# A change to a kernel

A Trainium2 kernel in Tile for eight cores. Each change is traced through the code before it is run; then its result is given, and at the end why.

## The inputs

From the reference program:

~~~python
kernel_name = 'mk_metaformer_d2_conv_nchw256_c907f2'
~~~

The reference program's inputs, by name, type and shape, before any split over the cores:

~~~text
x: bfloat16 [1, 256, 64, 64]
L0_conv_w_qkv: bfloat16 [768, 256]
L0_conv_w_proj: bfloat16 [256, 256]
L0_conv_temperature: bfloat16 [8, 1, 1]
L0_ffn_router_w: bfloat16 [8, 256]
L0_ffn_w1: bfloat16 [8, 256, 256]
L0_ffn_b1: bfloat16 [8, 256]
L0_ffn_w2: bfloat16 [8, 256, 256]
L0_ffn_b2: bfloat16 [8, 256]
L1_conv_theta_w: bfloat16 [128, 256]
L1_conv_theta_b: bfloat16 [128]
L1_conv_phi_w: bfloat16 [128, 256]
L1_conv_phi_b: bfloat16 [128]
L1_conv_g_w: bfloat16 [128, 256]
L1_conv_g_b: bfloat16 [128]
L1_conv_wz_w: bfloat16 [256, 128]
L1_conv_wz_b: bfloat16 [256]
L1_ffn_Wg: bfloat16 [256, 8]
L1_ffn_bg: bfloat16 [8]
L1_ffn_W1: bfloat16 [8, 256, 1024]
L1_ffn_b1: bfloat16 [8, 1024]
L1_ffn_W2: bfloat16 [8, 1024, 256]
L1_ffn_b2: bfloat16 [8, 256]
~~~

## The kernel

This version passes the check below. Parts that the changes do not touch are left out, as marked.

~~~python
import math
import concourse.bass as bass
import concourse.tile as tile
from concourse import mybir
from concourse.kernels.custom_comms.mesh import tile_mesh_allgather_device, tile_mesh_alltoall_device
F32 = mybir.dt.float32
BF = mybir.dt.bfloat16
ACT = mybir.ActivationFunctionType
ALU = mybir.AluOpType
AX = mybir.AxisListType
LOGIT_CAP = 32.0
GROUPS = [list(range(8))]
def input_shard_spec():
    return {"x": (None, None, ("core_a", "core_b", "hbm"), None)}
def kernel(tc, ins, outs):
    nc = tc.nc
    out = outs[0]
    xd = ins["x"][:, :, :, :].rearrange("a (k p) h w -> p (a k) (h w)", p=128)
    from contextlib import ExitStack
    with ExitStack() as es, ExitStack() as pa:
        const = es.enter_context(tc.sbuf_pool(name="const", bufs=1))
        wpool = es.enter_context(tc.sbuf_pool(name="wts", bufs=1))
# ... lines 23 to 30 left out
        xown = kq.tile([128, 2, 512], BF, name="xown")
        nc.sync.dma_start(out=xown[:], in_=xd)
        wq_n = st_.tile([128, 6, 256], BF, name="wq_n")
        wsrc = ins["L0_conv_w_qkv"][:, :].rearrange("(j p) c -> p j c", p=128)
        nc.scalar.dma_start(out=wq_n[:, 0:4], in_=wsrc[:, 0:4])
        temp = const.tile([128, 8], BF, name="temp")
        nc.sync.dma_start(out=temp[:], in_=ins["L0_conv_temperature"][:, :, :].rearrange("h a b -> (a b) h").to_broadcast([128, 8]))
# ... lines 38 to 40 left out
        def nat(name, shape, src):
            t = wpool.tile(shape, BF, name=name)
            nc.sync.dma_start(out=t[:], in_=src)
            return t
        wp_n = nat("wp_n", [128, 2, 256], ins["L0_conv_w_proj"][:, :].rearrange("(j p) c -> p j c", p=128))
        rt_n = nat("rt_n", [8, 256], ins["L0_ffn_router_w"][:, :])
        th_n = nat("th_n", [128, 256], ins["L1_conv_theta_w"][:, :])
        ph_n = nat("ph_n", [128, 256], ins["L1_conv_phi_w"][:, :])
# ... lines 49 to 62 stand in the diff
        nc.gpsimd.affine_select(out=ident[:], in_=ident[:], compare_op=ALU.not_equal, fill=1.0, base=0,
                                pattern=[[-1, 128]], channel_multiplier=1)
        qm = [kq.tile([128, 4, 512], BF, name=f"qm{i}") for i in range(2)]
# ... lines 66 to 69 left out
        ones_row = const.tile([1, 128], BF, name="ones_row")
        nc.vector.memset(ones_row[:], 1.0)
# ... lines 72 to 80 left out
        identf = const.tile([128, 128], F32, name="identf")
        nc.gpsimd.tensor_copy(out=identf[:], in_=ident[:])
        tmx = const.tile([1, 2], F32, name="tmx")
        nc.gpsimd.tensor_tensor(out=tmx[:, 0:1], in0=temp[0:1, 0:1], in1=temp[0:1, 0:1], op=ALU.mult)
        for h in range(1, 8):
            nc.gpsimd.tensor_tensor(out=tmx[:, 1:2], in0=temp[0:1, h:h + 1], in1=temp[0:1, h:h + 1], op=ALU.mult)
# ... lines 87 to 90 left out
        projT = wpool.tile([128, 2, 256], BF, name="projT")
        routT = wpool.tile([128, 2, 8], F32, name="routT")
        thT_w = wpool.tile([128, 2, 128], BF, name="thT_w")
        phT_w = wpool.tile([128, 2, 128], BF, name="phT_w")
        gT_w = wpool.tile([128, 2, 128], BF, name="gT_w")
        wzT = wpool.tile([128, 256], BF, name="wzT")
        b1b = wpool.tile([128, 64], F32, name="b1b")
        b1a = wpool.tile([128, 16], F32, name="b1a")
        thbf = wpool.tile([128, 1], F32, name="thbf")
        phbf = wpool.tile([128, 1], F32, name="phbf")
        nc.gpsimd.tensor_copy(out=thbf[:], in_=thb[:])
# ... lines 102 to 107 stand in the diff
        wgx = wpool.tile([128, 2, 2, 8], BF, name="wgx")
# ... lines 109 to 115 stand in the diff
        sup = ExitStack()
        ups = sup.enter_context(tc.psum_pool(name="ups", bufs=1))
        def al_m(shape, dt):
# ... lines 119 to 134 left out
        def wmean(j, on_act):
            if on_act:
                nc.scalar.activation(out=junk[:], in_=wq_n[:, j], func=ACT.Copy, scale=1.0 / 256.0, accum_out=wsum[:, j:j + 1])
            else:
                nc.vector.tensor_reduce(out=wsum[:, j:j + 1], in_=wlate[:, j // 2] if j in (1, 3) else wq_n[:, j], axis=AX.X, op=ALU.add)
                nc.vector.tensor_scalar(out=wsum[:, j:j + 1], in0=wsum[:, j:j + 1], scalar1=1.0 / 256.0, scalar2=None, op0=ALU.mult)
        def wtrans(j, late=False):
# ... lines 142 to 145 left out
            pt = al_m(sh_, F32) if late else ups.tile(sh_, F32, name=wslot[j])
            for k in range(2):
                nc.tensor.matmul(out=pt[:, k], lhsT=wc[:, k * 128:(k + 1) * 128],
                                 rhs=identd[:].rearrange("p a b d -> p (a b d)") if j < 2 else ident[:], start=True, stop=True)
# ... lines 150 to 155 left out
            (nc.vector.tensor_copy if late else nc.scalar.copy)(out=dst, in_=pt[:])
# ... lines 157 to 229 left out
        def qk_gen(p):
            sq = prep.tile([128, 3, 256], BF, name="ksq")
            raw = prep.tile([128, 3, 256], BF, name="kraw")
            for i in range(3):
# ... lines 234 to 236 left out
                nc.vector.tensor_tensor(out=sq[:, i], in0=raw[:, i], in1=raw[:, i], op=ALU.mult)
# ... lines 238 to 260 left out
        def tr(dst, srcs, n=128):
            pt = al_m([128, len(srcs), n], BF)
            for i, s_ in enumerate(srcs):
                nc.tensor.transpose(out=pt[:, i], in_=s_, identity=ident[:n, :n])
            nc.vector.tensor_copy(out=dst, in_=pt[:])
        def late_weights():
            for j in range(2):
                tr(projT[:, :, j * 128:(j + 1) * 128], [wp_n[:, j, k * 128:(k + 1) * 128] for k in range(2)])
                yield True
            tr(routT[:], [rt_n[:, k * 128:(k + 1) * 128] for k in range(2)], n=8)
            yield True
            tr(b1a[:].unsqueeze(1), [b1a_n[:]], n=16)
# ... lines 273 to 282 stand in the diff
                tr(d[:], [s_[:, k * 128:(k + 1) * 128] for k in range(2)])
                yield True
            tr(wzT[:].rearrange("p (j c) -> p j c", j=2), [wz_n[:, j] for j in range(2)])
            yield True
            tr(b1b[:].unsqueeze(1), [b1b_n[:]], n=64)
            yield True
            cm = al_m([128, 8], F32)
            for k in range(2):
                nc.tensor.matmul(out=cm[:], lhsT=ones_sq[:], rhs=wg[:, k], start=(k == 0), stop=(k == 1))
            nc.vector.scalar_tensor_tensor(out=wgc[:], in0=cm[:].unsqueeze(1).to_broadcast([128, 2, 8]), scalar=-1.0 / 256.0, in1=wgf[:],
                                           op0=ALU.mult, op1=ALU.add)
# ... lines 294 to 302 left out
            nc.vector.tensor_copy(out=wzg[:, 0], in_=cw[:])
            nc.vector.tensor_tensor(out=wzg[:, 1], in0=cw[:], in1=wzg[:, 0], op=ALU.subtract)
        with tc.manual_schedule(engines={mybir.EngineType.PE, mybir.EngineType.Activation, mybir.EngineType.DVE}):
# ... lines 306 to 309 left out
            nc.vector.tensor_copy(out=identd[:], in_=ident[:].rearrange("p (a d) -> p a d", a=2).unsqueeze(2).to_broadcast([128, 2, 2, 64]))
            wmean(2, False)
            nc.scalar.activation(out=xsq[:], in_=xown[:], func=ACT.Square)
# ... lines 313 to 316 left out
            stat_mm(0, xown)
# ... lines 318 to 358 left out
            for t2 in range(2):
                vp = (ups if t2 else aps).tile([128, 2, 256], F32, name="uc" if t2 else "av")
                for i in range(2):
                    tb = t2 * 2 + i
# ... lines 363 to 365 left out
                for i in range(2):
                    tb = t2 * 2 + i
# ... lines 368 to 392 left out
        attn = [act.tile([128, 4, 64], BF, name=f"attn{p}") for p in range(4)]
        def gating(lg, cb, full, tanh):
# ... lines 395 to 405 left out
            else:
                nc.vector.tensor_tensor(out=d[:], in0=lgs[:], in1=m8[:, :, 0:1].to_broadcast([128, n, 8]), op=ALU.subtract)
            mk = bp.tile([128, n, 8], F32, name="mk")
            nc.vector.tensor_tensor(out=mk[:], in0=lgs[:], in1=m8[:, :, 1:2].to_broadcast([128, n, 8]), op=ALU.is_ge)
# ... lines 410 to 414 left out
            if tanh:
                nc.vector.tensor_scalar(out=ex[:], in0=ex[:], scalar1=0.5, scalar2=0.5, op0=ALU.mult, op1=ALU.add)
                if not full:
                    nc.vector.tensor_tensor(out=cb, in0=mk[:], in1=ex[:], op=ALU.mult)
                    return
            nc.vector.tensor_tensor(out=mk[:], in0=mk[:], in1=ex[:], op=ALU.mult)
# ... lines 421 to 424 left out
            else:
                z = bp.tile([128, n], F32, name="z")
                nc.vector.tensor_reduce(out=z[:], in_=ex[:], axis=AX.X, op=ALU.add)
                nc.vector.scalar_tensor_tensor(out=sm[:], in0=z[:], scalar=1e-12, in1=sm[:], op0=ALU.mult, op1=ALU.max)
            rs = bp.tile([128, n, 1], F32, name="rs")
            nc.vector.reciprocal(out=rs[:, :, 0], in_=sm[:])
            nc.vector.tensor_tensor(out=cb, in0=mk[:], in1=rs[:].to_broadcast([128, n, 8]), op=ALU.mult)
# ... lines 432 to 445 left out
        def run_to(g_, n):
            for _ in range(n):
                next(g_)
        def run(g_):
            for _ in g_:
# ... lines 451 to 459 stand in the diff
            ln_stats(x1[:], mv[:, 0])
            rs_ = bp.tile([128, 1, 1], F32, name="lnr")
            yield from ln_rstd(rs_[:], mv[:], 1e-5)
            th = bp.tile([128, 256], F32, name="th")
            nc.vector.tensor_scalar(out=th[:], in0=x1[:], scalar1=mv[:, 0, 0:1], scalar2=rs_[:, 0], op0=ALU.subtract, op1=ALU.mult)
            nc.gpsimd.tensor_tensor(out=x2[:, p], in0=x1[:], in1=th[:], op=ALU.add)
            yield True
            tp = al([128, 2, 128], F32)
            t32 = bp.tile([128, 2, 128], F32, name="t32")
            for k in range(2):
                nc.tensor.transpose(out=tp[:, k], in_=th[:, k * 128:(k + 1) * 128], identity=identf[:])
# ... lines 471 to 474 left out
            lg = al([128, 1, 8], F32)
            for k in range(2):
                nc.tensor.matmul(out=lg[:, 0], lhsT=t32[:, k], rhs=routT[:, k], start=(k == 0), stop=(k == 1))
            yield from gating(lg[:], cb0[:, p:p + 1], True, p == 3)
            yield
        def block_h(p, al, direct):
            for g in range(4 if direct else 8):
                n = 4 if direct else 2
                hp_ = al([128, n, 128], F32)
# ... lines 484 to 488 left out
                nc.vector.tensor_tensor(out=hpre[p][:, n * g:n * g + n], in0=hp_[:],
                                        in1=b1a[:, n * g:n * g + n].unsqueeze(2).to_broadcast([128, n, 128]), op=ALU.add)
                yield True
        def block_cb(p, al):
            cbx = bp.tile([128, 8, 128], BF, name="cbx")
            nc.vector.tensor_copy(out=cbx[:], in_=cb0[:, p].unsqueeze(2).to_broadcast([128, 8, 128]))
            yield True
            for q in range(4):
                cp = al([128, 2, 128], F32)
                for i in range(2):
# ... lines 499 to 506 stand in the diff
            yield from block_front(p, al_m)
            queue.append(block_h(p, al_m, False))
            queue.append(block_cb(p, al_m))
        def block_y(p, al, act_done):
# ... lines 511 to 514 left out
            for m in range(2):
                nc.vector.tensor_tensor(out=hv[:, :, m], in0=hv[:, :, m], in1=cbB[p][:], op=ALU.mult)
            y = al([128, 256], F32)
            nc.tensor.matmul(out=y[:], lhsT=cbT0[:, p], rhs=b2a[:], start=True, stop=False)
# ... lines 519 to 521 left out
        units = [(p, r, t2, hf, hh) for p in range(4) for r in range(8) for t2 in range(2) for hf in range(2) for hh in range(2)]
# ... lines 523 to 530 left out
        def emit_s(b):
            us = batches[b]
            s = sps.tile([128, 2, 512], F32, name="s")
            for x_, (p, r, t2, hf, hh) in enumerate(us):
                rg = 64 * hf + 32 * hh
                if r + t2 + rg == 0:
                    qmask(p)
                nc.tensor.matmul(out=s[:, x_], lhsT=kall[p][:, r, t2 * 128:(t2 + 1) * 128], rhs=qm[p % 2][:, rg // 32], start=True, stop=True)
            pt = pp.tile([128, 2, 512], BF, name="p")
            nc.scalar.activation(out=pt[:, 0:len(us)], in_=s[:, 0:len(us)], func=ACT.Exp)
            return pt
        def emit_av(b, pt):
            for x_, (p, r, t2, hf, hh) in enumerate(batches[b]):
                first = r + t2 + hf + hh == 0
                if first:
                    avs[0] = aps.tile([128, 2, 4, 33], F32, name="av")
                av = avs[0]
                last = r == 7 and t2 + hf == 2
                vv = vall[p][:, r].rearrange("p (t h d) -> p t h d", t=4, h=2)[:, hf * 2 + t2, hh]
                for qb in range(4):
                    nc.tensor.matmul(out=av[:, hh, qb], lhsT=pt[:, x_, qb * 128:(qb + 1) * 128], rhs=vv,
                                     start=(first and qb == 0), stop=last, skip_group_check=True)
                if last and hh == 1:
                    rc = bp.tile([128, 2, 4], F32, name="rc")
                    nc.vector.reciprocal(out=rc[:], in_=av[:, :, :, 32])
                    for h2 in range(2):
                        nc.vector.tensor_tensor(out=attn[p][:, :, h2 * 32:(h2 + 1) * 32], in0=av[:, h2, :, 0:32],
                                                in1=rc[:, h2].unsqueeze(2).to_broadcast([128, 4, 32]), op=ALU.mult)
                    if p < 3:
                        queue.append(block_in_attention(p))
        with tc.manual_schedule(engines={mybir.EngineType.PE, mybir.EngineType.Activation}):
            ptiles = {b: emit_s(b) for b in range(3)}
            for b in range(len(batches)):
                if b + 3 < len(batches):
# ... lines 565 to 576 left out
            while queue:
                run(queue.pop(0))
        def guarded_attention():
            for p in range(4):
                qmask(p)
                qp = qm[p % 2]
                av = aps.tile([128, 2, 4, 33], F32, name="av")
                for hh in range(2):
# ... lines 585 to 598 left out
                    for qb in range(4):
                        nc.tensor.matmul(out=np_[:, qb * 128:(qb + 1) * 128], lhsT=nmb[:, qb:qb + 1], rhs=ident[:], start=True, stop=True)
                    nc.vector.tensor_copy(out=nrow[:], in_=np_[:])
                    for u in range(32):
                        r, t2, hf = u // 4, (u // 2) % 2, u % 2
                        if hf == 0:
                            s = sps.tile([128, 2, 512], F32, name="s")
                            pt = pp.tile([128, 2, 512], BF, name="p")
                        nc.tensor.matmul(out=s[:, hf], lhsT=kall[p][:, r, t2 * 128:(t2 + 1) * 128], rhs=qp[:, 2 * hf + hh], start=True, stop=False)
                        nc.tensor.matmul(out=s[:, hf], lhsT=ones_row[:], rhs=nrow[:], start=False, stop=True)
                        if hf == 0:
                            continue
                        nc.scalar.activation(out=pt[:], in_=s[:], func=ACT.Exp)
                        vv = vall[p][:, r].rearrange("p (t h d) -> p t h d", t=4, h=2)
                        for hf in range(2):
                            for qb in range(4):
                                nc.tensor.matmul(out=av[:, hh, qb], lhsT=pt[:, hf, qb * 128:(qb + 1) * 128], rhs=vv[:, hf * 2 + t2, hh],
                                                 start=(hh == 0 and u == 1 and hf == 0 and qb == 0), stop=(u == 31 and hf == 1), skip_group_check=True)
                rc = bp.tile([128, 2, 4], F32, name="rc")
                nc.vector.reciprocal(out=rc[:], in_=av[:, :, :, 32])
                for h2 in range(2):
                    nc.vector.tensor_tensor(out=attn[p][:, :, h2 * 32:(h2 + 1) * 32], in0=av[:, h2, :, 0:32],
                                            in1=rc[:, h2].unsqueeze(2).to_broadcast([128, 4, 32]), op=ALU.mult)
                if p < 3:
                    for g_ in (block_front(p, al_m), block_h(p, al_m, False), block_cb(p, al_m)):
                        run(g_)
        need_max = nc.values_load(big[0:1, 0:1], min_val=0, max_val=1)
        with tc.If(need_max > 0):
            guarded_attention()
        pa.close()
        with ExitStack() as pb:
            ps = pb.enter_context(tc.psum_pool(name="ps", bufs=4))
            hp = pb.enter_context(tc.psum_pool(name="hp", bufs=4))
# ... lines 632 to 636 left out
            t1 = pb.enter_context(tc.sbuf_pool(name="t1", bufs=1))
            cbB.append(cv.tile([128, 8, 128], BF, name="cbB3"))
            hpre.append(cv.tile([128, 16, 128], BF, name="hpre3"))
            def al_p(shape, dt):
                return ps.tile(shape, dt, name="ps")
            def al_h(shape, dt):
                return hp.tile(shape, dt, name="h")
            def to_ch(dst, src, dt, idn, pool, also=None):
                for k in range(2):
                    pt = pool([128, 4, 2, 64], dt)
                    for p in range(4):
                        nc.tensor.transpose(out=pt[:, p].rearrange("p j i -> p (j i)"), in_=src[:, p, k * 128:(k + 1) * 128], identity=idn)
                    for i, d in enumerate([dst] if also is None else [dst, also]):
                        dv = d[:, k].rearrange("p (j b i) -> p j b i", j=2, b=4)
                        (nc.vector.tensor_copy if i == 0 else nc.scalar.copy)(out=dv, in_=pt[:].rearrange("p b j i -> p j b i"))
            mhalf = t1.tile([128, 1], F32, name="mhalf")
            nc.gpsimd.memset(mhalf[:], -0.5)
            iota = t1.tile([128, 1024], mybir.dt.float16, name="iota")
            tri = t1.tile([128, 128], BF, name="tri")
# ... lines 656 to 658 left out
            nc.gpsimd.affine_select(out=tri[:], in_=ones_sq[:], compare_op=ALU.is_gt, fill=0.0, base=0, pattern=[[1, 128]], channel_multiplier=-1)
            with tc.manual_schedule(engines={mybir.EngineType.Activation, mybir.EngineType.PE, mybir.EngineType.DVE}):
                for p in range(3):
                    nc.scalar.activation(out=hpre[p][:], in_=hpre[p][:], func=ACT.Gelu)
                def hmul(p, m):
                    hv = hpre[p][:].rearrange("p (e m) t -> p e m t", m=2)
                    nc.vector.tensor_tensor(out=hv[:, :, m], in0=hv[:, :, m], in1=cbB[p][:], op=ALU.mult)
                mv4 = t1.tile([128, 4, 2], F32, name="mv4")
                def warm(n):
                    wu = hp.tile([128, 512], F32, name="h")
                    for i in range(n):
                        nc.tensor.matmul(out=wu[:], lhsT=ident[:], rhs=w2b[:, 0, 0:2].rearrange("p a c -> p (a c)"), start=True, stop=True)
                def y_mm(p):
                    y = ps.tile([128, 256], F32, name="ps")
                    nc.tensor.matmul(out=y[:], lhsT=cbT0[:, p], rhs=b2a[:], start=True, stop=False)
# ... lines 674 to 680 left out
                def h3(g):
# ... lines 682 to 684 left out
                        for k in range(2):
                            nc.tensor.matmul(out=hp_[:, i], lhsT=w1a[:, em // 2, k, (em % 2) * 128:(em % 2 + 1) * 128], rhs=thT0[:, 3, k],
                                             start=(k == 0), stop=(k == 1))
# ... lines 688 to 696 stand in the diff
                x1 = bp.tile([128, 256], F32, name="x1")
                nc.vector.tensor_tensor(out=x1[:], in0=pr[:], in1=x0[:, 3], op=ALU.add)
                mv = bp.tile([128, 1, 2], F32, name="mv")
# ... lines 700 to 707 left out
                nc.vector.tensor_scalar(out=th3[:], in0=x1[:], scalar1=mv[:, 0, 0:1], scalar2=rs_[:], op0=ALU.subtract, op1=ALU.mult)
                nc.gpsimd.tensor_tensor(out=x2[:, 3], in0=x1[:], in1=th3[:], op=ALU.add)
                tp = al_p([128, 2, 128], F32)
                t32 = bp.tile([128, 2, 128], F32, name="t32")
                for k in range(2):
                    nc.tensor.transpose(out=tp[:, k], in_=th3[:, k * 128:(k + 1) * 128], identity=identf[:])
                nc.vector.tensor_copy(out=thT0[:, 3], in_=tp[:])
                nc.vector.tensor_copy(out=t32[:], in_=tp[:])
                lg = al_p([128, 1, 8], F32)
# ... lines 717 to 722 left out
                ga = gating(lg[:], cb0[:, 3:4], True, True)
                next(ga)
                hmul(2, 1)
                run(ga)
                cbx = bp.tile([128, 8, 128], BF, name="cbx")
                nc.vector.tensor_copy(out=cbx[:], in_=cb0[:, 3].unsqueeze(2).to_broadcast([128, 8, 128]))
# ... lines 729 to 731 left out
                y_add(1, y1)
                for q in range(2):
                    cp = al_p([128, 4, 128], F32)
# ... lines 735 to 742 stand in the diff
                y2 = y_mm(2)
                y3 = y_mm(3)
                tc.keep_in_program_order(nc.scalar.preload_act_table_set("natural_log_exp_and_others"))
                rs4 = t1.tile([128, 4, 1], F32, name="rs4")
                xhb = cv.tile([128, 4, 256], BF, name="xhb")
                xhT = cv.tile([128, 2, 512], BF, name="xhT")
                px = t1.tile([128, 2, 2, 2, 64], BF, name="px")
                xp = t1.tile([128, 2, 2, 2, 32], BF, name="xp")
# ... lines 751 to 753 left out
                def xh_a(h):
                    run(ln_rstd(rs4[:, 2 * h:2 * h + 2], mv4[:, 2 * h:2 * h + 2], 1e-6))
                def xh_b(h):
                    for p in (2 * h, 2 * h + 1):
                        nc.vector.tensor_scalar(out=xhb[:, p], in0=x2[:, p], scalar1=mv4[:, p, 0:1], scalar2=rs4[:, p], op0=ALU.subtract, op1=ALU.mult)
                def pool_half(h):
                    pts = [al_p([128, 2, 2, 64], BF) for _ in range(2)]
                    for k in range(2):
                        for i in range(2):
                            nc.tensor.transpose(out=pts[k][:, i].rearrange("p j i -> p (j i)"), in_=xhb[:, 2 * h + i, k * 128:(k + 1) * 128], identity=ident[:])
                    for k in range(2):
                        (nc.scalar.copy if k else nc.vector.tensor_copy)(
# ... lines 766 to 777 left out
                mine = t1.tile([128, 256], BF, name="mine")
                xpf = xp[:].rearrange("p k j h w -> p k (j h w)")
                pph = [ps.tile([128, 128], F32, name="ps") for _ in range(2)]
                for k in range(2):
                    nc.tensor.matmul(out=pph[0][:], lhsT=phT_w[:, k], rhs=xpf[:, k], start=(k == 0), stop=(k == 1))
                nc.scalar.activation(out=mine[:, 0:128], in_=pph[0][:], func=ACT.Identity, bias=phbf[:])
# ... lines 784 to 786 left out
                tsend = t1.tile([128, 8, 64], BF, name="tsend")
                for h in range(2):
                    tp = hp.tile([128, 256], F32, name="h")
# ... lines 790 to 793 left out
                    if h:
                        nc.scalar.activation(out=to, in_=ti, func=ACT.Identity, bias=thbf[:])
                    else:
# ... lines 797 to 803 stand in the diff
                tile_mesh_allgather_device(tc, gall[:], mine[:, 128:256], "R p f -> S p R f", replica_groups=GROUPS, stream="gg")
                tqv = tq[:].rearrange("p s (g j) -> p j (s g)", j=4)
                x4 = t1.tile([128, 4, 256], F32, name="x4")
                rsp = t1.tile([128, 4, 2], F32, name="rsp")
                nc.vector.tensor_scalar(out=rsp[:, :, 0:1], in0=rs4[:], scalar1=1.0, scalar2=None, op0=ALU.add)
                nc.vector.tensor_tensor(out=rsp[:, :, 1:2], in0=rs4[:], in1=mv4[:, :, 0:1], op=ALU.mult)
                for p in range(4):
                    nc.vector.tensor_scalar(out=x4[:, p], in0=x2[:, p], scalar1=rsp[:, p, 0:1], scalar2=rsp[:, p, 1:2], op0=ALU.mult, op1=ALU.subtract)
# ... lines 812 to 815 left out
                x4T = t1.tile([128, 4, 2, 128], F32, name="x4T")
                lga = t1.tile([128, 4, 8], F32, name="lga")
                def x4_t(p):
                    pt = ps.tile([128, 2, 128], F32, name="ps")
                    for k in range(2):
                        nc.tensor.transpose(out=pt[:, k], in_=x4[:, p, k * 128:(k + 1) * 128], identity=identf[:])
                    nc.scalar.copy(out=x4T[:, p], in_=pt[:])
                def logit(p):
                    lg = ps.tile([128, 8], F32, name="ps")
                    for k in range(2):
                        nc.tensor.matmul(out=lg[:], lhsT=x4T[:, p, k], rhs=wgc[:, k], start=(k == 0), stop=(k == 1))
                    nc.scalar.copy(out=lga[:, p], in_=lg[:])
                nmx = t1.tile([128, 4, 3], F32, name="nmx")
                m2t = t1.tile([128, 4, 128], BF, name="m2t")
                prow, pTs = {}, {}
                def scores(tb):
                    prow[tb] = cv.tile([128, 8, 128], BF, name=f"prow{tb % 2}")
                    sm = []
                    for i in range(2):
                        sm.append(hp.tile([128, 512], F32, name="h"))
                        for r in range(4):
                            nc.tensor.matmul(out=sm[i][:, r * 128:(r + 1) * 128], lhsT=tqv[:, tb], rhs=every[:, i * 4 + r], start=True, stop=True)
                        nc.vector.tensor_reduce(out=nmx[:, tb, i:i + 1], in_=sm[i][:], axis=AX.X, op=ALU.max, negate=True)
                    nc.vector.tensor_tensor(out=nmx[:, tb, 2:3], in0=nmx[:, tb, 0:1], in1=nmx[:, tb, 1:2], op=ALU.min)
                    for i in range(2):
                        nc.scalar.activation(out=prow[tb][:, 4 * i:4 * i + 4], in_=sm[i][:].rearrange("p (r t) -> p r t", r=4), func=ACT.Exp,
                                             bias=nmx[:, tb, 2:3])
                def turn(tb):
                    pTs[tb] = cv.tile([128, 8, 128], BF, name=f"pT{tb % 2}")
                    for i in range(2):
                        pt = ps.tile([128, 4, 128], BF, name="ps")
                        for r in range(4):
                            nc.tensor.transpose(out=pt[:, r], in_=prow[tb][:, 4 * i + r], identity=ident[:])
                        (nc.vector.tensor_copy if i or tb else nc.scalar.copy)(out=pTs[tb][:, 4 * i:4 * i + 4], in_=pt[:])
                def weigh(tb):
                    a2 = ps.tile([128, 129], F32, name="ps")
                    for r in range(8):
                        nc.tensor.matmul(out=a2[:], lhsT=pTs[tb][:, r], rhs=g1[:, r], start=(r == 0), stop=(r == 7))
                    rc2 = small.tile([128, 1], F32, name="rc2")
                    nc.vector.reciprocal(out=rc2[:], in_=a2[:, 128:129])
                    nc.vector.tensor_scalar(out=m2t[:, tb], in0=a2[:, 0:128], scalar1=rc2[:], scalar2=None, op0=ALU.mult)
                scores(0)
                scores(1)
                x4_t(0)
                x4_t(1)
                turn(0)
                scores(2)
# ... lines 863 to 874 left out
            f2 = hbs.enter_context(tc.sbuf_pool(name="f2", bufs=1, side="right"))
            thb = cbB[0][:].rearrange("p a c -> p (a c)").rearrange("p (a c) -> p a c", a=4)
            thS = f2.tile([128, 2, 1536], BF, name="thS")
# ... lines 878 to 884 stand in the diff
            cb = t1.tile([128, 4, 8], F32, name="cb")
            sc = t1.tile([128, 4, 16], F32, name="sc")
            nc.gpsimd.memset(sc[:], 0.0)
            mv5 = t1.tile([128, 4, 2], F32, name="mv5")
            rs5 = t1.tile([128, 4, 1], F32, name="rs5")
            lgs = t1.tile([128, 4, 8], F32, name="lgs1")
            m8 = t1.tile([128, 4, 8], F32, name="m81")
            mkb = t1.tile([128, 4, 8], BF, name="mkb")
            PE_, ACT_, DVE_ = mybir.EngineType.PE, mybir.EngineType.Activation, mybir.EngineType.DVE
            with tc.manual_schedule(engines={PE_, ACT_, DVE_}):
                bst5 = t1.tile([128, 4, 6], F32, name="bst5")
# ... lines 896 to 906 stand in the diff
                nc.vector.bn_stats(out=bst5[:, 3], in_=x4[:, 3])
                for p in range(4):
                    nc.vector.bn_aggr(out=mv5[:, p], in_=bst5[:, p])
# ... lines 910 to 912 left out
                nc.vector.tensor_tensor(out=lga[:], in0=lgb[:], in1=lga[:], op=ALU.add)
                run(ln_rstd(rs5[:], mv5[:], 1e-5))
                tc.keep_in_program_order(nc.scalar.preload_act_table_set("gelu_and_others"))
                nmr = t1.tile([128, 4, 1], F32, name="nmr")
                nc.vector.scalar_tensor_tensor(out=nmr[:], in0=mv5[:, :, 0:1], scalar=-1.0, in1=rs5[:], op0=ALU.mult, op1=ALU.mult)
                for p in range(4):
                    nc.scalar.activation(out=thb[:, p], in_=x4[:, p], func=ACT.Identity, scale=rs5[:, p], bias=nmr[:, p])
                for p in range(4):
                    nc.vector.scalar_tensor_tensor(out=lgs[:, p], in0=lga[:, p], scalar=rs5[:, p], in1=bg[:], op0=ALU.mult, op1=ALU.add)
                for p in range(4):
                    nc.vector.max(out=m8[:, p], in_=lgs[:, p])
                nc.vector.tensor_tensor(out=mkb[:], in0=lgs[:], in1=m8[:, :, 1:2].to_broadcast([128, 4, 8]), op=ALU.is_ge)
                rk = ps.tile([128, 5, 8], F32, name="ps")
                for p in range(4):
                    nc.tensor.matmul(out=rk[:, 4], lhsT=ones_sq[:], rhs=mkb[:, p], start=(p == 0), stop=(p == 3))
                for p in range(4):
                    nc.tensor.matmul(out=rk[:, p], lhsT=tri[:], rhs=mkb[:, p], start=True, stop=(p == 0))
                    for q in range(p):
                        nc.tensor.matmul(out=rk[:, p], lhsT=ones_sq[:], rhs=mkb[:, q], start=False, stop=(q == p - 1))
                warm(11)
                hm = t1.tile([128, 4, 1], F32, name="hm1")
                nc.vector.tensor_tensor(out=hm[:], in0=m8[:, :, 0:1], in1=m8[:, :, 1:2], op=ALU.add)
                dd = t1.tile([128, 4, 8], F32, name="dd1")
                nc.vector.scalar_tensor_tensor(out=dd[:], in0=hm[:].to_broadcast([128, 4, 8]), scalar=-0.5, in1=lgs[:], op0=ALU.mult, op1=ALU.add)
                nc.scalar.activation(out=dd[:], in_=dd[:], func=ACT.Tanh)
                nc.vector.tensor_copy(out=sc[:, 0, 8:16], in_=rk[:, 4])
                for i, d in enumerate((1, 2, 4)):
                    nc.vector.tensor_tensor(out=sc[:, i + 1, 8:16], in0=sc[:, i, 8:16], in1=sc[:, i, 8 - d:16 - d], op=ALU.add)
                pos = t1.tile([128, 4, 8], F32, name="pos")
                nc.vector.scalar_tensor_tensor(out=pos[:], in0=rk[:, 0:4], scalar=1.0, in1=sc[:, 3:4, 7:15].to_broadcast([128, 4, 8]),
                                               op0=ALU.add, op1=ALU.add)
                nc.vector.tensor_tensor(out=pos[:], in0=pos[:], in1=mkb[:], op=ALU.mult)
                p8 = t1.tile([128, 4, 8], F32, name="p8")
                for p in range(4):
                    nc.vector.max(out=p8[:, p], in_=pos[:, p])
                cnt = t1.tile([1, 16], mybir.dt.int32, name="cnt")
# ... lines 949 to 959 left out
                gp = [ps.tile([128, 512], F32, name="ps") for _ in range(4)]
                for p in range(4):
                    s1, s2 = [the_p.tile([128, 1024], BF, name="the") if p == 1 else hb.tile([128, 1024], BF, name=f"wa{i}") for i in range(2)]
# ... lines 963 to 965 left out
                for n_, p in enumerate((0, 2, 1, 3)):
# ... lines 967 to 972 left out
                for i in range(2):
                    for k in range(2):
                        (nc.scalar.copy if k else nc.vector.tensor_copy)(out=thS[:, k, i * 512:(i + 1) * 512], in_=gp[2 * k + i][:])
                w12 = t1.tile([128, 4, 2], F32, name="w12")
                def weights():
                    nc.vector.tensor_scalar(out=dd[:], in0=dd[:], scalar1=0.5, scalar2=0.5, op0=ALU.mult, op1=ALU.add)
                    nc.vector.tensor_tensor(out=cb[:], in0=dd[:], in1=mkb[:], op=ALU.mult)
                    eq = t1.tile([128, 4, 8], F32, name="eq")
# ... lines 981 to 986 stand in the diff
                    for i in range(2):
                        nc.vector.tensor_scalar(out=a[i][:], in0=iota[:], scalar1=p8[:, p, i:i + 1], scalar2=w12[:, p, i:i + 1],
                                                op0=ALU.is_equal, op1=ALU.mult)
                    nc.gpsimd.tensor_tensor(out=sel[:, p], in0=a[0][:], in1=a[1][:], op=ALU.add)
                def wsel_t(b):
# ... lines 992 to 1002 stand in the diff
                hT = {}
                def fetch(e):
# ... lines 1005 to 1008 left out
                    the[e] = the_p.tile([128, 2, 512], BF, name="the")
# ... lines 1010 to 1017 left out
                def up(e, m):
# ... lines 1019 to 1022 left out
                    h = hp.tile([128, 512], F32, name="h")
# ... lines 1024 to 1026 left out
                    nc.scalar.activation(out=hT[e][:, m].shape_from_register(ra), in_=h[:].shape_from_register(ra), func=ACT.Gelu,
                                         bias=b1b[:, e * 8 + m:e * 8 + m + 1])
                def down(e, k):
                    rp, _, rv = regs[e]
                    y = ps.tile([128, 512], F32, name="ps")
# ... lines 1032 to 1039 left out
                def y_t(q):
                    for i in range(2):
                        pt = ps.tile([128, 2, 2, 128], BF, name="ps")
                        c = 4 * q + 2 * i
                        for b in range(2):
                            for k in range(2):
# ... lines 1046 to 1064 stand in the diff
                for m in range(8):
                    up(0, m)
                for e in range(7):
# ... lines 1068 to 1072 left out
                    for m in range(8):
                        up(e + 1, m)
                        next(d2[m // 4])
                        if m % 4 == 3:
                            run(d2[m // 4])
                    if e == 3:
                        cb_t()
                    if e > 3:
                        for b in ((0, 1, 2), (3, 4, 5), (6, 7))[e - 4]:
                            wsel_t(b)
# ... lines 1083 to 1099 stand in the diff
            hbs.close()
            fp_ = pb.enter_context(tc.sbuf_pool(name="fp_", bufs=1, side="right"))
            for t2 in range(2):
                fin = fp_.tile([128, 8, 512], BF, name=f"fin{t2}")
                tile_mesh_allgather_device(tc, fin[:], x5T[t2][:].rearrange("p k t -> p (k t)"), "R p f -> S p R f", replica_groups=GROUPS,
                                           stream=f"o{t2}")
                fv = fin[:].rearrange("p r (k t) -> p r k t", k=2)
                for k in range(2):
                    for r in range(0, 8, 4):
                        (nc.sync if r else nc.scalar).dma_start(out=ov[:, t2, r:r + 4, k], in_=fv[:, r:r + 4, k])
~~~

## The check

Each version is built for the chip and then run in the instruction-level simulator with its race detector on. The run must end, and the outputs must be finite and agree with the reference within bounds. A version can fail by a data race, a semaphore race, a deadlock, NaN or inf, wrong values, a read of memory that it has not written, or a refusal by the build. The simulator fills memory that was never written with NaN and refuses most reads of bytes that still belong to an earlier tile. Tile gives a tile its slot at its first write; tiles of one tag take their slots in the order in which the code first writes them, while other ready work may be reordered; a deadlock over slots is found when the kernel is built.

## Change 1, to the kernel above

~~~diff
--- before.py
+++ after.py
@@ -49,14 +49,11 @@
         g_n = nat("g_n", [128, 256], ins["L1_conv_g_w"][:, :])
         wz_n = nat("wz_n", [128, 2, 128], ins["L1_conv_wz_w"][:, :].rearrange("(j p) c -> p j c", p=128))
         b1b_n = nat("b1b_n", [64, 128], ins["L1_ffn_b1"][:, :].rearrange("e (m p) -> (e m) p", p=128))
-        b2a = nat("b2a", [8, 256], ins["L0_ffn_b2"][:, :])
         thb = nat("thb", [128, 1], ins["L1_conv_theta_b"][:].unsqueeze(1))
         phb = nat("phb", [128, 1], ins["L1_conv_phi_b"][:].unsqueeze(1))
-        gb = nat("gb", [1, 128], ins["L1_conv_g_b"][:].unsqueeze(0))
         wzb = nat("wzb", [128, 256], ins["L1_conv_wz_b"][:].unsqueeze(0).to_broadcast([128, 256]))
         wg = nat("wg", [128, 2, 8], ins["L1_ffn_Wg"][:, :].rearrange("(k p) e -> p k e", p=128))
         bg = nat("bg", [128, 8], ins["L1_ffn_bg"][:].unsqueeze(0).to_broadcast([128, 8]))
-        b2b = nat("b2b", [8, 256], ins["L1_ffn_b2"][:, :])
         b1a_n = nat("b1a_n", [16, 128], ins["L0_ffn_b1"][:, :].rearrange("e (m p) -> (e m) p", p=128))
         ident = const.tile([128, 128], BF, name="ident")
         nc.gpsimd.memset(ident[:], 0.0)
@@ -102,6 +99,12 @@
         nc.gpsimd.tensor_copy(out=phbf[:], in_=phb[:])
         ones_sq = wpool.tile([128, 128], BF, name="ones_sq")
         nc.gpsimd.memset(ones_sq[:], 1.0)
+        b2a, b2b, gb = [wpool.tile([128, n], BF, name=f"bias{i}") for i, n in enumerate((256, 256, 128))]
+        for t in (b2a, b2b, gb):
+            nc.gpsimd.memset(t[:], 0.0)
+        nc.sync.dma_start(out=b2a[0:128:16], in_=ins["L0_ffn_b2"][:, :])
+        nc.sync.dma_start(out=b2b[0:128:16], in_=ins["L1_ffn_b2"][:, :])
+        nc.sync.dma_start(out=gb[0:1], in_=ins["L1_conv_g_b"][:].unsqueeze(0))
         wgf = wpool.tile([128, 2, 8], F32, name="wgf")
         nc.gpsimd.tensor_copy(out=wgf[:], in_=wg[:])
         wgc = wpool.tile([128, 2, 8], F32, name="wgc")
@@ -109,7 +112,7 @@
         wzg = wpool.tile([128, 2, 8], BF, name="wzg")
         x2 = act.tile([128, 4, 256], F32, name="x2")
         cb0 = act.tile([128, 4, 8], F32, name="cb0")
-        cbT0 = act.tile([8, 4, 128], BF, name="cbT0")
+        cbT0 = act.tile([128, 4, 128], BF, name="cbT0")
         thT0 = act.tile([128, 4, 2, 128], BF, name="thT0")
         aps = pa.enter_context(tc.psum_pool(name="aps", bufs=1))
         mps = pa.enter_context(tc.psum_pool(name="mps", bufs=1))
@@ -273,10 +276,8 @@
             yield True
             for p in range(4):
                 pt = al_m([128, 2, 128], BF)
-                for j in range(2):
-                    for k in range(2):
-                        nc.tensor.transpose(out=pt[64 * j:64 * j + 64, k], in_=xown[:, k, j * 256 + p * 64:j * 256 + p * 64 + 64],
-                                            identity=ident[:])
+                for k in range(2):
+                    nc.tensor.transpose(out=pt[:, k], in_=xown[:, k].rearrange("p (j r) -> p j r", j=2)[:, :, p * 64:p * 64 + 64], identity=ident[:])
                 nc.vector.tensor_copy(out=x0[:, p].rearrange("p (k c) -> p k c", k=2), in_=pt[:])
                 yield True
             for d, s_ in ((thT_w, th_n), (phT_w, ph_n), (gT_w, g_n)):
@@ -451,9 +452,8 @@
                 pass
         def block_front(p, al):
             pr = al([128, 256], F32)
-            for j in range(2):
-                for kk in range(2):
-                    nc.tensor.matmul(out=pr[64 * j:64 * j + 64], lhsT=attn[p][:, 2 * j + kk], rhs=projT[:, kk], start=(kk == 0), stop=(kk == 1))
+            for kk in range(2):
+                nc.tensor.matmul(out=pr[:], lhsT=attn[p][:, kk:4:2], rhs=projT[:, kk], start=(kk == 0), stop=(kk == 1))
             x1 = bp.tile([128, 256], F32, name="x1")
             nc.vector.tensor_tensor(out=x1[:], in0=pr[:], in1=x0[:, p], op=ALU.add)
             mv = bp.tile([128, 1, 2], F32, name="mv")
@@ -499,8 +499,8 @@
                     nc.tensor.matmul(out=cp[:, i], lhsT=cbx[:, 2 * q + i], rhs=ident[:], start=True, stop=True)
                 nc.vector.tensor_copy(out=cbB[p][:, 2 * q:2 * q + 2], in_=cp[:])
                 yield True
-            ct = al([8, 128], F32)
-            nc.tensor.transpose(out=ct[:], in_=cb0[:, p], identity=identf[:])
+            ct = al([128, 128], F32)
+            nc.tensor.matmul(out=ct[:], lhsT=cbx[:, :, 0:16], rhs=ident[:], start=True, stop=True)
             nc.vector.tensor_copy(out=cbT0[:, p], in_=ct[:])
             yield True
         def block_in_attention(p):
@@ -688,9 +688,8 @@
                     for i in range(4):
                         nc.scalar.activation(out=hpre[3][:, 4 * g + i], in_=hp_[:, i], func=ACT.Gelu, bias=b1a[:, 4 * g + i:4 * g + i + 1])
                 pr = al_p([128, 256], F32)
-                for j in range(2):
-                    for kk in range(2):
-                        nc.tensor.matmul(out=pr[64 * j:64 * j + 64], lhsT=attn[3][:, 2 * j + kk], rhs=projT[:, kk], start=(kk == 0), stop=(kk == 1))
+                for kk in range(2):
+                    nc.tensor.matmul(out=pr[:], lhsT=attn[3][:, kk:4:2], rhs=projT[:, kk], start=(kk == 0), stop=(kk == 1))
                 hmul(0, 0)
                 hmul(0, 1)
                 y0 = y_mm(0)
@@ -735,8 +734,8 @@
                     for i in range(4):
                         nc.tensor.matmul(out=cp[:, i], lhsT=cbx[:, 4 * q + i], rhs=ident[:], start=True, stop=True)
                     nc.vector.tensor_copy(out=cbB[3][:, 4 * q:4 * q + 4], in_=cp[:])
-                ct = al_p([8, 128], F32)
-                nc.tensor.transpose(out=ct[:], in_=cb0[:, 3], identity=identf[:])
+                ct = al_p([128, 128], F32)
+                nc.tensor.matmul(out=ct[:], lhsT=cbx[:, :, 0:16], rhs=ident[:], start=True, stop=True)
                 nc.vector.tensor_copy(out=cbT0[:, 3], in_=ct[:])
                 hmul(3, 0)
                 hmul(3, 1)
@@ -797,7 +796,7 @@
                         nc.vector.tensor_scalar(out=to, in0=ti, scalar1=thbf[:], scalar2=None, op0=ALU.add)
                 for k in range(2):
                     nc.tensor.matmul(out=pph[1][:], lhsT=xpf[:, k], rhs=gT_w[:, k], start=(k == 0), stop=False)
-                nc.tensor.matmul(out=pph[1][:], lhsT=ones_row[:], rhs=gb[:], start=False, stop=True)
+                nc.tensor.matmul(out=pph[1][:], lhsT=ones_sq[:], rhs=gb[:], start=False, stop=True)
                 tq = t1.tile([128, 8, 64], BF, name="tq")
                 tile_mesh_alltoall_device(tc, tq[:], tsend[:], replica_groups=GROUPS, stream="th")
                 nc.scalar.copy(out=mine[:, 128:256], in_=pph[1][:])
@@ -878,7 +877,8 @@
             yS = f2.tile([128, 2, 1536], BF, name="yS")
             nc.gpsimd.memset(thS[:, :, 1024:1536], 0.0)
             sel = f2.tile([128, 4, 1024], BF, name="sel")
-            cbT = t1.tile([8, 512], BF, name="cbT")
+            cbT = t1.tile([128, 512], BF, name="cbT")
+            cbr = t1.tile([128, 4, 8, 16], BF, name="cbr")
             wselT = f2.tile([128, 8, 512], BF, name="wselT")
             yR = hpre[0][:].rearrange("p (b k) c -> p b k c", k=2)
             x5T = [t1.tile([128, 2, 256], BF, name=f"x5T{i}") for i in range(2)]
@@ -896,11 +896,10 @@
                 pz = [ps.tile([128, 256], F32, name="ps") for _ in range(4)]
                 lgb = hp.tile([128, 4, 8], F32, name="h")
                 for p in range(4):
-                    for j in range(2):
-                        mq = m2t[:, 2 * j + p // 2, (p % 2) * 64:(p % 2) * 64 + 64]
-                        nc.tensor.matmul(out=pz[p][64 * j:64 * j + 64], lhsT=mq, rhs=wzT[:], start=True, stop=True)
-                        for i in range(2):
-                            nc.tensor.matmul(out=lgb[64 * j:64 * j + 64, p], lhsT=mq, rhs=wzg[:, i], start=(i == 0), stop=(i == 1))
+                    mq = m2t[:, p // 2:4:2, (p % 2) * 64:(p % 2) * 64 + 64]
+                    nc.tensor.matmul(out=pz[p][:], lhsT=mq, rhs=wzT[:], start=True, stop=True)
+                    for i in range(2):
+                        nc.tensor.matmul(out=lgb[:, p], lhsT=mq, rhs=wzg[:, i], start=(i == 0), stop=(i == 1))
                     nc.vector.tensor_tensor(out=x4[:, p], in0=pz[p][:], in1=x4[:, p], op=ALU.add)
                     if p:
                         nc.vector.bn_stats(out=bst5[:, p - 1], in_=x4[:, p - 1])
@@ -981,6 +980,7 @@
                     nc.vector.tensor_tensor(out=eq[:], in0=pos[:], in1=p8[:, :, 0:1].to_broadcast([128, 4, 8]), op=ALU.is_equal)
                     nc.vector.tensor_tensor(out=eq[:], in0=eq[:], in1=cb[:], op=ALU.mult)
                     nc.vector.tensor_reduce(out=w12[:, :, 0], in_=eq[:], axis=AX.X, op=ALU.add)
+                    nc.vector.tensor_copy(out=cbr[:], in_=cb[:].unsqueeze(3).to_broadcast([128, 4, 8, 16]))
                     nc.vector.tensor_scalar(out=w12[:, :, 1], in0=w12[:, :, 0], scalar1=-1.0, scalar2=1.0, op0=ALU.mult, op1=ALU.add)
                 def wsel(p):
                     a = [hb.tile([128, 1024], BF, name=f"wa{i}") for i in range(2)]
@@ -992,11 +992,12 @@
                     pt = ps.tile([128, 4, 2, 64], BF, name="ps")
                     for p in range(4):
                         nc.tensor.transpose(out=pt[:, p].rearrange("p j i -> p (j i)"), in_=sel[:, p, b * 128:(b + 1) * 128], identity=ident[:])
-                    nc.vector.tensor_copy(out=wselT[:, b].rearrange("p (j b i) -> p j b i", j=2, b=4), in_=pt[:].rearrange("p b j i -> p j b i"))
+                    (nc.scalar.copy if b > 5 else nc.vector.tensor_copy)(out=wselT[:, b].rearrange("p (j b i) -> p j b i", j=2, b=4), in_=pt[:].rearrange("p b j i -> p j b i"))
                 def cb_t():
-                    pt = ps.tile([8, 4, 2, 64], F32, name="ps")
+                    pt = ps.tile([128, 4, 2, 64], F32, name="ps")
                     for p in range(4):
-                        nc.tensor.transpose(out=pt[:, p].rearrange("p j i -> p (j i)"), in_=cb[:, p], identity=identf[:])
+                        nc.tensor.matmul(out=pt[:, p].rearrange("p j i -> p (j i)"), lhsT=cbr[:, p].rearrange("p e c -> p (e c)"), rhs=ident[:],
+                                         start=True, stop=True)
                     nc.vector.tensor_copy(out=cbT[:].rearrange("p (j b i) -> p j b i", j=2, b=4), in_=pt[:].rearrange("p b j i -> p j b i"))
                 yst = [cbB[i][:].rearrange("p a c -> p (a c)").rearrange("p (k c) -> p k c", k=2) for i in (1, 2)]
                 the = {}
@@ -1046,19 +1047,18 @@
                                 nc.tensor.transpose(out=pt[:, b, k], in_=yS[:, k, (c + b) * 128:(c + b + 1) * 128], identity=ident[:])
                         (nc.scalar.copy if i else nc.vector.tensor_copy)(out=yR[:, c:c + 2], in_=pt[:])
                 acc = []
+                def combine_biases(t2):
+                    acc.append(hp.tile([128, 2, 256], F32, name="h"))
+                    for k in range(2):
+                        nc.tensor.matmul(out=acc[t2][:, k], lhsT=b2b[:, k * 128:(k + 1) * 128], rhs=cbT[:, t2 * 256:t2 * 256 + 256],
+                                         start=(k == 0), stop=False, skip_group_check=True)
+                        nc.tensor.matmul(out=acc[t2][:, k], lhsT=wzT[:, k * 128:(k + 1) * 128],
+                                         rhs=m2t[:, 2 * t2:2 * t2 + 2].rearrange("p a q -> p (a q)"), start=False, stop=False, skip_group_check=True)
                 def combine(t2, q):
-                    if q == 0:
-                        acc.append(hp.tile([128, 2, 256], F32, name="h"))
-                        for k in range(2):
-                            nc.tensor.matmul(out=acc[t2][:, k], lhsT=b2b[:, k * 128:(k + 1) * 128], rhs=cbT[:, t2 * 256:t2 * 256 + 256],
-                                             start=(k == 0), stop=False, skip_group_check=True)
-                            nc.tensor.matmul(out=acc[t2][:, k], lhsT=wzT[:, k * 128:(k + 1) * 128],
-                                             rhs=m2t[:, 2 * t2:2 * t2 + 2].rearrange("p a q -> p (a q)"), start=False, stop=False, skip_group_check=True)
                     for k in range(2):
                         for b in range(4 * q, 4 * q + 4):
                             nc.tensor.matmul(out=acc[t2][:, k], lhsT=yR[:, b, k], rhs=wselT[:, b, t2 * 256:t2 * 256 + 256], start=False, stop=(b == 7),
                                              skip_group_check=True)
-                            yield
                 fetch(0)
                 fetch(1)
                 weights()
@@ -1083,17 +1083,15 @@
                 d2 = [down(7, 0), down(7, 1)]
                 run_to(d2[0], 4)
                 run_to(d2[1], 4)
-                y_t(0)
+                combine_biases(0)
                 run(d2[0])
                 run(d2[1])
-                c0 = combine(0, 0)
-                run_to(c0, 4)
+                y_t(0)
                 y_t(1)
-                run(c0)
+                combine_biases(1)
                 for t2 in range(2):
-                    if t2:
-                        run(combine(1, 0))
-                    run(combine(t2, 1))
+                    combine(t2, 0)
+                    combine(t2, 1)
                     nc.vector.tensor_tensor(out=x5T[t2][:].rearrange("p k (b i) -> p k b i", b=4), in0=acc[t2][:].rearrange("p k (b i) -> p k b i", b=4),
                                             in1=x4T[:, :, :, t2 * 64:t2 * 64 + 64].rearrange("p b k i -> p k b i"), op=ALU.add)
             ov = out[:, :, :, :].rearrange("a (k p) (r t h) w -> p t r (a k) (h w)", p=128, r=8, t=2)
~~~

### Trace

1. Hunks in order.
 - b2a, gb and b2b lose their 8-row and 1-row `nat` tiles.
 - Three [128, n] BF tiles `bias0..2` replace them, with memset on GpSimd and a sync DMA into rows 0, 16, ..., 112 (gb: row 0).
 - `cbT0` grows from 8 to 128 partitions.
 - The x0 transposes go from four 64-row ones to two 128-row ones per p.
 - `pr` in `block_front` and in the p = 3 section becomes one group of two matmuls.
 - `ct` becomes a matmul of `cbx[:, :, 0:16]` with ident, in both places.
 - The gb matmul takes `ones_sq`.
 - `cbT` grows to 128 rows and `cbr` [128,4,8,16] is new.
 - `pz` and `lgb` use full-height stationary operands.
 - `weights()` fills `cbr`.
 - `wsel_t` copies on ScalarE for b = 6, 7.
 - `cb_t` uses matmuls.
 - `combine` is split into `combine_biases` and `combine`, without yields, and the tail order moves.

2. Bias tiles. The loop `nc.gpsimd.memset(t[:], 0.0)` writes all 128 rows. Then `nc.sync.dma_start(out=b2a[0:128:16], ...)` writes 8 rows from an [8,256] source. The shapes agree, since 128/16 = 8. Could the memset land after the DMA? Both touch the same tile, and Tile tracks write after write and generates the semaphore. The partition step of 16 sits in dim 0. The Trainium skill's DMA page takes the partition from dim 0 only and warns about later dims stepping partitions, which this pattern does not do. The step-of-one-row rule on its SBUF page is for compute engines. k is 8 engines, which the semaphore count allows for. No cast occurs, because the earlier `nat` copies loaded the same sources into BF.

3. Names. `b2a`, `b2b` and `gb` are now bound later. Their printed readers (`y_mm`, `block_y`, the `pph[1]` matmul, `combine_biases`) all run after that point. Lines 66 to 90 are partly left out; nothing printed there reads them. The comprehension's `n` and the loop's `t` do not disturb `nat`, which has its own local `t`.

4. `cbT0`. `cbx[t, e, c] = cb0[t, p, e]` for every c, from the broadcast copy. The stationary operand [128, 8, 16] has 128 columns, numbered 16e + c. Multiplying by ident gives ct[16e + c, t] = cb[t, e]. For e = 0 rows 0..15, e = 3 rows 48..63, e = 7 rows 112..127: all 128 rows are written, so the copy into `cbT0[:, p]` leaves none unwritten. Then y = sum over 128 rows of cbT0 times b2a. Rows 16e meet b2[e], and the other rows meet 0.0. The sum is the old one. The operand was formerly rounded to BF on the copy to `cbT0` and is now rounded in `cbx`, the same rounding. ct takes 512 bytes per partition, inside a bank.

5. Does `cbx` live long enough? In `block_cb` its last read is now the ct matmul, after the q loop in the same generator. The next `cbx` tile is first written by a later `block_cb` or the p = 3 section, and its slot release depends on all readers. The PE reaches the ct matmul without needing the next `cbx`, so no slot cycle forms.

6. The x0 transposes. `xown[:, k]` is [128, 512]; split (j r) with r = 256, then sliced p*64..p*64+64. Column j*64 + i is element j*256 + p*64 + i, the same element the old line sent to out row 64j + i. At p = 3, j = 1 the last column is 256 + 192 + 63 = 511, in bounds. Is a stationary operand with two free dims legal? The SBUF page gives operands as start address plus several step/num pairs, with partitions from dim 0. Here dim 0 steps one row and later dims stay within it. Output is `pt[:, k]`, 128 columns of BF, unit step and even length, so the 2-byte transpose rule on pair writes is satisfied. Whether the builder demands a two-dim `in_` is not printed.

7. `pr`. `attn[p][:, kk:4:2]` picks indices kk and kk + 2, that is 2j + kk for j = 0, 1. Columns run (j, i), so output rows are 64j + i. start falls on kk = 0 and stop on kk = 1. Formerly there were two groups on separate halves; now one group covers four quadrants, and its first_mm clears them all. The result matches x0's row order.

8. The gb matmul. pph[1] is accumulated with start=False from `ones_sq` (K = 128) against gb, where row 0 holds the bias and rows 1..127 are zero. The sum is gb on each of 128 output rows. K agrees on both sides.

9. `pz` and `lgb`. `m2t[:, p // 2:4:2, ...]`: p = 0 gives 0, 2 at columns 0..63; p = 1 the same at 64..127; p = 3 gives 1, 3 at 64..127. Old index was 2j + p//2, so they match. For `lgb[:, p]`, i = 0 starts and clears the bits of the bank, while groups for smaller p are already complete and their data stay. i = 1 follows directly and adds in its own columns. Correct sums result.

10. `cbr` and `cb_t`. In `weights()` cb is written by `tensor_tensor(out=cb[:], ...)` before the copy, and both are on VectorE in order under Tile's tracked dependence. The copy is partition plus three dims with a step-0 inner input, SBUF to SBUF. `weights()` runs before the loop and `cb_t()` at e == 3, so `cbr` is written first. Its matmul output `pt[:, p]` is 128 fp32 columns; the four fill 2 KiB, one bank. Each start=True clears bits, and nothing accumulates. `cbT` gets all 128 rows. `cbr` costs 1024 bytes per partition; the other tiles keep their per-partition sizes. The total cannot be formed from the printed lines.

11. `wsel_t` on ScalarE for b = 6, 7. It reads PSUM `pt` and writes SBUF `wselT[:, b]`, which ScalarE may do. These calls come at e = 6 after all `up(7, m)`, so ScalarE's earlier Gelus depend only on earlier PE matmuls. The transposes wait for `ps` slots whose readers precede them. No cycle appears. Copy is filler in every table set.

12. The tail. With no `yield`, `combine` is now a plain function and is called plainly; no `run(combine(...))` remains. `combine_biases(0)` takes one "h" tile and `combine_biases(1)` a second, with four slots, and all `up` tiles have readers already issued. acc[0] is appended first, then acc[1], so indices match.

13. Does start only at k = 0 hold? acc is [128, 2, 256] F32, exactly one bank. The k = 0 b2b matmul clears the bank's bits; the k = 1 one finds clear bits and overwrites, then wzT adds. No other first_mm targets that bank until it is released, though `y_t`, `down` and the other acc run in between, because two live tiles never share a bank. `combine(0, 0)` adds b = 0..3 and `combine(0, 1)` adds 4..7, each once per k; the same holds for t2 = 1.

14. Moving `y_t(0)` after `run(d2[...])` only delays a reader of `yS`. Could a finished `down(7)` overwrite columns 0..511 that `y_t(0)` wants? The final sum needs `yS` complete, and `y_t(1)` also ran after it before; a later read sees finished sums. `ps` has four slots, and the d2 tiles are drained before `y_t` asks. `y_t(0)` and `y_t(1)` take four tiles with copies following.

15. Weighing. Indices, K sizes, accumulation flags and write-before-read all close. The riskiest new access is the stationary operand `cbx[:, :, 0:16]` paired with the sparse bias rows, closed by `nc.sync.dma_start(out=b2a[0:128:16], ...)` over a full zero memset. What remains open is builder acceptance of three-dim stationary operands and 1 KiB of SBUF. The forecast is that the check is passed.

Verdict before the run: it passes the check (chance of passing: 85 in 100).

### Result

The version was refused by the build.

~~~text
AssertionError: matmul: the stationary operand (lhsT) lowers to [[1024, 128], [256, 2], [1, 64]], which must be a [K, M] pattern with exactly one free dimension (got 3 dims including the partition dim); slice or rearrange lhsT so its free dims merge (the compiler back end: "RHS AP can only have one free dimension")
~~~

## Trying a fix

The message refuses a stationary operand with two free dims. Its numbers are `xown`'s: a row of 2*512 = 1024 elements, j step 256 count 2, then 64 unit steps. So the new x0 transpose set it off; steps 6 and 15 only left acceptance open. The same slip stands in `attn[p][:, kk:4:2]` and `attn[3][:, kk:4:2]` (steps 128 and 1), `mq` (256 and 1) and both `cbx[:, :, 0:16]` (128 and 1). Each needs one free step. For `cbx` every eighth element of its flat 1024 gives 128 columns, and column m reads expert m//16, which keeps the padded `ct`. The other operands' two 64-column runs share no single step without a copy or new layout, so those lines alone return to half-height forms.

~~~diff
--- before.py
+++ after.py
@@ -277,6 +277,8 @@
             for p in range(4):
                 pt = al_m([128, 2, 128], BF)
-                for k in range(2):
-                    nc.tensor.transpose(out=pt[:, k], in_=xown[:, k].rearrange("p (j r) -> p j r", j=2)[:, :, p * 64:p * 64 + 64], identity=ident[:])
+                for j in range(2):
+                    for k in range(2):
+                        nc.tensor.transpose(out=pt[64 * j:64 * j + 64, k], in_=xown[:, k, j * 256 + p * 64:j * 256 + p * 64 + 64],
+                                            identity=ident[:])
                 nc.vector.tensor_copy(out=x0[:, p].rearrange("p (k c) -> p k c", k=2), in_=pt[:])
                 yield True
@@ -453,6 +455,7 @@
         def block_front(p, al):
             pr = al([128, 256], F32)
-            for kk in range(2):
-                nc.tensor.matmul(out=pr[:], lhsT=attn[p][:, kk:4:2], rhs=projT[:, kk], start=(kk == 0), stop=(kk == 1))
+            for j in range(2):
+                for kk in range(2):
+                    nc.tensor.matmul(out=pr[64 * j:64 * j + 64], lhsT=attn[p][:, 2 * j + kk], rhs=projT[:, kk], start=(kk == 0), stop=(kk == 1))
             x1 = bp.tile([128, 256], F32, name="x1")
             nc.vector.tensor_tensor(out=x1[:], in0=pr[:], in1=x0[:, p], op=ALU.add)
@@ -501,5 +504,5 @@
                 yield True
             ct = al([128, 128], F32)
-            nc.tensor.matmul(out=ct[:], lhsT=cbx[:, :, 0:16], rhs=ident[:], start=True, stop=True)
+            nc.tensor.matmul(out=ct[:], lhsT=cbx[:].rearrange("p e c -> p (e c)")[:, 0:1024:8], rhs=ident[:], start=True, stop=True)
             nc.vector.tensor_copy(out=cbT0[:, p], in_=ct[:])
             yield True
@@ -689,6 +692,7 @@
                         nc.scalar.activation(out=hpre[3][:, 4 * g + i], in_=hp_[:, i], func=ACT.Gelu, bias=b1a[:, 4 * g + i:4 * g + i + 1])
                 pr = al_p([128, 256], F32)
-                for kk in range(2):
-                    nc.tensor.matmul(out=pr[:], lhsT=attn[3][:, kk:4:2], rhs=projT[:, kk], start=(kk == 0), stop=(kk == 1))
+                for j in range(2):
+                    for kk in range(2):
+                        nc.tensor.matmul(out=pr[64 * j:64 * j + 64], lhsT=attn[3][:, 2 * j + kk], rhs=projT[:, kk], start=(kk == 0), stop=(kk == 1))
                 hmul(0, 0)
                 hmul(0, 1)
@@ -736,5 +740,5 @@
                     nc.vector.tensor_copy(out=cbB[3][:, 4 * q:4 * q + 4], in_=cp[:])
                 ct = al_p([128, 128], F32)
-                nc.tensor.matmul(out=ct[:], lhsT=cbx[:, :, 0:16], rhs=ident[:], start=True, stop=True)
+                nc.tensor.matmul(out=ct[:], lhsT=cbx[:].rearrange("p e c -> p (e c)")[:, 0:1024:8], rhs=ident[:], start=True, stop=True)
                 nc.vector.tensor_copy(out=cbT0[:, 3], in_=ct[:])
                 hmul(3, 0)
@@ -897,8 +901,9 @@
                 lgb = hp.tile([128, 4, 8], F32, name="h")
                 for p in range(4):
-                    mq = m2t[:, p // 2:4:2, (p % 2) * 64:(p % 2) * 64 + 64]
-                    nc.tensor.matmul(out=pz[p][:], lhsT=mq, rhs=wzT[:], start=True, stop=True)
-                    for i in range(2):
-                        nc.tensor.matmul(out=lgb[:, p], lhsT=mq, rhs=wzg[:, i], start=(i == 0), stop=(i == 1))
+                    for j in range(2):
+                        mq = m2t[:, 2 * j + p // 2, (p % 2) * 64:(p % 2) * 64 + 64]
+                        nc.tensor.matmul(out=pz[p][64 * j:64 * j + 64], lhsT=mq, rhs=wzT[:], start=True, stop=True)
+                        for i in range(2):
+                            nc.tensor.matmul(out=lgb[64 * j:64 * j + 64, p], lhsT=mq, rhs=wzg[:, i], start=(i == 0), stop=(i == 1))
                     nc.vector.tensor_tensor(out=x4[:, p], in0=pz[p][:], in1=x4[:, p], op=ALU.add)
                     if p:
~~~

Every printed stationary operand now has one free step: `cbx` lowers to step 8 count 128 within its row of 1024, and the half-height lines are those that passed before. The padded bias tiles, `cbr`, `cbT` and the new tail stay. What the refusal may have hidden is an SBUF total with the added 1 KiB of `cbr` and three bias tiles, or a slot cycle in the reordered tail. Both look less likely than a pass. Chance of passing: 84 in 100.

The patched version passed the check.

The run confirms that the build accepts the flat `cbx` read with step 8 and that the padded bias tiles, `cbr`, `cbT` and the new tail pass with it; the patched version was not run on a chip. The patch cures the fault for the check and adds no order. It gives up the full-height x0 transposes and the full-height `pr`, `pz` and `lgb` matmuls. No hunk was tested alone. Of the SBUF that the try named, only `cbr` is new: a tile of fewer partitions reserves its bytes on all 128, so the three bias tiles take the same bytes per partition as the ones they replace.

## Why change 1 failed

The deciding rule comes from the build's message: a stationary operand must be `[K, M]` with exactly one free dimension, so its free dims have to merge into one step. The call is `nc.tensor.transpose`, whose `in_` serves as `lhsT`, and so the rule reaches it too.

Before the change, the split on `j` protected three of the four forms, since each operand was one 64-column run. In the fourth, `ct` was a transpose of `cb0[:, p]`, whose 8 columns are contiguous.

On a chip. The build refuses this version, so no program exists and nothing reaches a chip.

The trace in hindsight. Step 6 failed. It asked "Is a stationary operand with two free dims legal?" and leaned on the SBUF page's step/num pairs, which describe the encoding of operands in general and do not settle what `lhsT` accepts. It then left builder acceptance as "not printed". Steps 4, 7 and 9 checked values and column order for the `cbx`, `attn` and `m2t` operands and never asked whether their free dims merge. Step 15 named acceptance as still open yet forecast a pass, and it took the risk of `cbx[:, :, 0:16]` as closed by the DMA over zeroed bias tiles, which settles the values and not the operand's form.

The printed diff held a cue: each removed `for j in range(2)` had given the stationary operand one contiguous 64-column run, and the change's own `cbr[:, p].rearrange("p e c -> p (e c)")` merges its dims first. Comparing the outer step with the length of the inner run (256 against 64, 128 against 64, 128 against 16) shows that the other four forms do not merge. The column mapping in steps 4, 6, 7 and 9 holds, and the patched version's flat read of `cbx` keeps that of step 4.

To carry over. When a change widens a matmul or transpose by slicing its stationary operand in two dims, lower that operand to [step, count] pairs and check that its free dims merge into one; correct column order is not enough.
